# A change to a kernel

A Trainium2 kernel in Tile for eight cores. Each change is traced through the code before it is run; then its result is given, and at the end why.

## The inputs

From the reference program:

~~~python
kernel_name = 'mk_seq_postln_d1_jaxref_r4_e8e2b7'
~~~

The reference program's inputs, by name, type and shape, before any split over the cores:

~~~text
L0_attn_x: bfloat16 [8, 512, 256]
L0_attn_Wk: bfloat16 [256, 256]
L0_attn_Wq: bfloat16 [256, 256]
L0_attn_Wv: bfloat16 [256, 256]
L0_attn_Wo: bfloat16 [256, 256]
L0_attn_bo: bfloat16 [256]
L0_attn_kln_g: bfloat16 [16]
L0_attn_kln_b: bfloat16 [16]
L0_attn_qln_g: bfloat16 [16]
L0_attn_qln_b: bfloat16 [16]
L0_ffn_router_w: bfloat16 [8, 256]
L0_ffn_router_b: bfloat16 [8]
L0_ffn_temperature: bfloat16 [1]
L0_ffn_wg: bfloat16 [8, 256, 512]
L0_ffn_wp: bfloat16 [8, 256, 512]
L0_ffn_wo: bfloat16 [8, 512, 256]
~~~

## The kernel

This version passes the check below.

~~~python
import concourse.bass as bass
import concourse.tile as tile
from concourse import mybir
F32 = mybir.dt.float32
BF = mybir.dt.bfloat16
I32 = mybir.dt.int32
ALU = mybir.AluOpType
ACTF = mybir.ActivationFunctionType
AX = mybir.AxisListType
EPS = 1e-5
def input_shard_spec():
    return {"L0_attn_x": (("core_a", "core_b", "hbm"), None, None)}
def kernel(tc, ins, outs):
    nc = tc.nc
    out = outs[0]
    x_d = ins["L0_attn_x"]
    with (
        tc.sbuf_pool(name="const", bufs=1) as cp,
        tc.sbuf_pool(name="wts", bufs=1) as wp_,
        tc.sbuf_pool(name="act", bufs=1) as ap_,
        tc.sbuf_pool(name="work", bufs=3) as wk,
        tc.psum_pool(name="ps_s", bufs=2) as ps_s,
        tc.psum_pool(name="ps_a", bufs=1) as ps_a,
        tc.psum_pool(name="ps_m", bufs=1) as ps_m,
        tc.psum_pool(name="ps_o", bufs=2) as ps_o,
    ):
        nc.scalar.preload_act_table_set("natural_log_exp_and_others")
        x_tok = ap_.tile([128, 4, 256], BF, name="x_tok")
        Wsb = {n: wp_.tile([128, 2, 256], BF, name=f"sb_{n}") for n in ("Wk", "Wq", "Wv", "Wo")}
        def load_w(eng, n):
            eng.dma_start(out=Wsb[n][:], in_=ins["L0_attn_" + n].rearrange("(b p) e -> p b e", p=128))
        p4 = cp.tile([16, 4], BF, name="p4")
        def load_p(eng, i):
            n = ("qln_g", "qln_b", "kln_g", "kln_b")[i]
            eng.dma_start(out=p4[:, i:i + 1], in_=ins["L0_attn_" + n].rearrange("(d o) -> d o", o=1))
        for hf in range(2):
            nc.sync.dma_start(out=x_tok[:, 2 * hf:2 * hf + 2], in_=x_d[0, 256 * hf:256 * hf + 256].rearrange("(b p) e -> p b e", p=128))
        load_w(nc.scalar, "Wk")
        load_w(nc.scalar, "Wq")
        load_p(nc.sync, 0)
        load_p(nc.sync, 1)
        load_p(nc.scalar, 2)
        load_p(nc.scalar, 3)
        load_w(nc.sync, "Wv")
        load_w(nc.sync, "Wo")
        rwb = cp.tile([8, 256], BF, name="rwb")
        nc.sync.dma_start(out=rwb[:], in_=ins["L0_ffn_router_w"][:, :])
        bo_b = cp.tile([128, 256], BF, name="bo_b")
        nc.sync.dma_start(out=bo_b[:], in_=ins["L0_attn_bo"][:].partition_broadcast(128))
        rb_b = cp.tile([128, 8], BF, name="rb_b")
        nc.sync.dma_start(out=rb_b[:], in_=ins["L0_ffn_router_b"][:].partition_broadcast(128))
        tmp_b = cp.tile([128, 1], BF, name="tmp_b")
        nc.sync.dma_start(out=tmp_b[:], in_=ins["L0_ffn_temperature"][:].partition_broadcast(128))
        wg = [wp_.tile([128, 2, 2, 512], BF, name=f"wg{h}") for h in range(4)]
        wpj = [wp_.tile([128, 2, 2, 512], BF, name=f"wpj{h}") for h in range(4)]
        wo = [wp_.tile([128, 2, 4, 256], BF, name=f"wo{h}") for h in range(4)]
        for h in range(4):
            e = slice(2 * h, 2 * h + 2)
            nc.sync.dma_start(out=wg[h][:], in_=ins["L0_ffn_wg"][e].rearrange("e (k p) f -> p e k f", p=128))
        for h in range(4):
            e = slice(2 * h, 2 * h + 2)
            nc.sync.dma_start(out=wpj[h][:], in_=ins["L0_ffn_wp"][e].rearrange("e (k p) f -> p e k f", p=128))
            nc.sync.dma_start(out=wo[h][:], in_=ins["L0_ffn_wo"][e].rearrange("e (k p) f -> p e k f", p=128))
        ident = cp.tile([128, 128], BF, name="ident")
        nc.gpsimd.memset(ident[:], 0.0)
        nc.gpsimd.affine_select(out=ident[:], in_=ident[:], compare_op=ALU.not_equal, fill=1.0, base=0, pattern=[[-1, 128]], channel_multiplier=1)
        blk = cp.tile([128, 8, 16], BF, name="blk")
        nc.vector.memset(blk[:], 1.0 / 16)
        nc.gpsimd.affine_select(out=blk[:], in_=blk[:], compare_op=ALU.is_ge, fill=0.0, base=0, pattern=[[-16, 8], [0, 16]], channel_multiplier=1)
        nc.gpsimd.affine_select(out=blk[:], in_=blk[:], compare_op=ALU.is_ge, fill=0.0, base=15, pattern=[[16, 8], [0, 16]], channel_multiplier=-1)
        blk2 = blk[:].rearrange("p a b -> p (a b)")
        cen = cp.tile([128, 128], BF, name="cen")
        nc.vector.tensor_tensor(out=cen[:], in0=ident[:], in1=blk2, op=ALU.subtract)
        r16 = cp.tile([16, 8, 16], BF, name="r16")
        nc.vector.tensor_copy(r16[:], ident[0:16, 0:16].unsqueeze(1).to_broadcast([16, 8, 16]))
        epsc = cp.tile([128, 1], F32, name="epsc")
        nc.vector.memset(epsc[:], EPS)
        mhalf = cp.tile([128, 1], F32, name="mhalf")
        nc.vector.memset(mhalf[:], -0.5)
        onesf = cp.tile([128, 128], F32, name="onesf")
        nc.vector.memset(onesf[:], 1.0)
        va = ap_.tile([128, 4, 16, 17], BF, name="va")
        nc.gpsimd.memset(va[:], 1.0)
        e0 = cp.tile([128, 128], BF, name="e0")
        nc.gpsimd.memset(e0[:], 0.0)
        nc.gpsimd.memset(e0[0:1, :], 1.0)
        aTs = ap_.tile([128, 2, 512], BF, name="aTs")
        nc.gpsimd.memset(aTs[:], 0.0)
        identf = cp.tile([128, 128], F32, name="identf")
        nc.gpsimd.tensor_copy(identf[:], ident[:])
        xT = ap_.tile([128, 2, 512], BF, name="xT")
        WT = {n: wp_.tile([128, 2, 256], BF, name=f"T_{n}") for n in Wsb}
        def xT_part(k):
            pt = ps_a.tile([128, 512], BF, name="pt", tag="a")
            for b in range(4):
                nc.tensor.transpose(pt[:, b * 128:(b + 1) * 128], x_tok[:, b, k * 128:(k + 1) * 128], ident[:])
            (nc.scalar.copy if k else nc.vector.tensor_copy)(xT[:, k, :], pt[:])
        def wT_cen(n, cp_eng):
            pw = ps_m.tile([128, 512], F32, name="pw", tag="m")
            for k in range(2):
                for fb in range(2):
                    nc.tensor.matmul(pw[:, k * 256 + fb * 128:k * 256 + fb * 128 + 128], lhsT=Wsb[n][:, fb, k * 128:(k + 1) * 128], rhs=cen[:], start=True, stop=True, skip_group_check=True)
            cp_eng(WT[n][:].rearrange("p k f -> p (k f)"), pw[:])
        def wT_plain(n, cp_eng):
            pw = ps_m.tile([128, 512], BF, name="pwb", tag="m")
            for k in range(2):
                for fb in range(2):
                    nc.tensor.transpose(pw[:, k * 256 + fb * 128:k * 256 + fb * 128 + 128], Wsb[n][:, fb, k * 128:(k + 1) * 128], ident[:])
            cp_eng(WT[n][:].rearrange("p k f -> p (k f)"), pw[:])
        kT = [ap_.tile([128, 512], BF, name=f"kT{c}") for c in range(2)]
        qm = [ap_.tile([128, 4, 8, 128], BF, name=f"qm{c}") for c in range(2)]
        def qk_norm(t, n, c):
            pq = ps_s.tile([128, 2, 512], F32, name="pq", tag="s")
            for k in range(2):
                nc.tensor.matmul(pq[:, 0, :], lhsT=WT[n][:, k, c * 128:(c + 1) * 128], rhs=xT[:, k, :], start=(k == 0), stop=(k == 1))
            sq = wk.tile([128, 512], BF, name="sq")
            nc.scalar.activation(sq[:], pq[:, 0, :], ACTF.Square)
            nc.tensor.matmul(pq[:, 1, :], lhsT=blk2, rhs=sq[:], start=True, stop=True)
            rs = wk.tile([128, 512], F32, name="rs")
            nc.scalar.activation(rs[:], pq[:, 1, :], ACTF.Ln, bias=epsc[:])
            nc.scalar.activation(rs[:], rs[:], ACTF.Exp, scale=-0.5)
            qn = wk.tile([128, 512], BF, name="qn")
            nc.vector.tensor_tensor(out=qn[:], in0=pq[:, 0, :], in1=rs[:], op=ALU.mult)
            return qn
        def k_fin(c, kn):
            nc.vector.tensor_scalar(out=kT[c][:], in0=kn[:], scalar1=gb[:, 2:3], scalar2=gb[:, 3:4], op0=ALU.mult, op1=ALU.add)
        def q_fin(c, qn):
            qv = qn[:].rearrange("p (b i) -> p b i", b=4)
            for a in range(8):
                eng = nc.gpsimd if a in (3, 6, 7) else nc.vector
                eng.tensor_scalar(out=qm[c][:, :, a, :], in0=qv, scalar1=sc[:, a:a + 1], scalar2=bs[:, a:a + 1], op0=ALU.mult, op1=ALU.add)
        def v_part(b):
            pv = ps_a.tile([128, 256], F32, name="pv", tag="a")
            for k in range(2):
                nc.tensor.matmul(pv[:], lhsT=xT[:, k, b * 128:(b + 1) * 128], rhs=WT["Wv"][:, k, :], start=(k == 0), stop=(k == 1))
            (nc.vector.tensor_copy if b % 2 else nc.scalar.copy)(va[:, b, :, 0:16], pv[:].rearrange("p (h d) -> p h d", d=16))
        xT_part(0)
        xT_part(1)
        wT_cen("Wk", nc.vector.tensor_copy)
        wT_cen("Wq", nc.scalar.copy)
        gb = cp.tile([128, 4], F32, name="gb")
        pgb4 = ps_a.tile([128, 4], F32, name="pgb4", tag="a")
        nc.tensor.matmul(pgb4[:], lhsT=r16[:].rearrange("p a d -> p (a d)"), rhs=p4[:], start=True, stop=True)
        nc.vector.tensor_copy(gb[:], pgb4[:])
        sc = cp.tile([128, 8], F32, name="sc")
        bs = cp.tile([128, 8], F32, name="bs")
        nc.vector.tensor_scalar(out=sc[:], in0=blk[:, :, 0], scalar1=gb[:, 0:1], scalar2=None, op0=ALU.mult)
        nc.vector.tensor_scalar(out=bs[:], in0=blk[:, :, 0], scalar1=gb[:, 1:2], scalar2=None, op0=ALU.mult)
        kn = qk_norm(1, "Wk", 0)
        qn = qk_norm(0, "Wq", 0)
        k_fin(0, kn)
        q_fin(0, qn)
        wT_plain("Wv", nc.vector.tensor_copy)
        kn = qk_norm(1, "Wk", 1)
        qn = qk_norm(0, "Wq", 1)
        for b in range(4):
            v_part(b)
        k_fin(1, kn)
        q_fin(1, qn)
        wT_plain("Wo", nc.vector.tensor_copy)
        rwf = cp.tile([8, 256], F32, name="rwf")
        nc.gpsimd.tensor_copy(rwf[:], rwb[:])
        rwT = cp.tile([128, 2, 8], F32, name="rwT")
        itemp = cp.tile([128, 1], F32, name="itemp")
        nitemp = cp.tile([128, 1], F32, name="nitemp")
        rbt = cp.tile([128, 8], F32, name="rbt")
        srw = cp.tile([128, 8], F32, name="srw")
        def router_setup():
            prw = ps_a.tile([128, 2, 8], F32, name="prw", tag="a")
            for k in range(2):
                nc.tensor.transpose(prw[:, k, :], rwf[:, k * 128:(k + 1) * 128], identf[0:8, 0:8])
            nc.vector.tensor_copy(rwT[:], prw[:])
            psr = ps_a.tile([128, 8], F32, name="psr", tag="a")
            for k in range(2):
                nc.tensor.matmul(psr[:], lhsT=onesf[:], rhs=rwT[:, k, :], start=(k == 0), stop=(k == 1))
            nc.vector.tensor_copy(srw[:], psr[:])
            nc.vector.tensor_scalar(out=itemp[:], in0=tmp_b[:], scalar1=0.1, scalar2=None, op0=ALU.max)
            nc.vector.reciprocal(itemp[:], itemp[:])
            nc.vector.tensor_scalar(out=nitemp[:], in0=itemp[:], scalar1=-1.0, scalar2=None, op0=ALU.mult)
            nc.vector.tensor_scalar(out=rbt[:], in0=rb_b[:], scalar1=itemp[:], scalar2=None, op0=ALU.mult)
        x1 = ap_.tile([128, 4, 256], F32, name="x1")
        x1b = ap_.tile([128, 4, 256], BF, name="x1b")
        x1T = ap_.tile([128, 2, 512], BF, name="x1T")
        la = ap_.tile([128, 4, 8], F32, name="la")
        cm = ap_.tile([8, 4], F32, name="cm")
        IBS = (0, 1, 2, 3)
        banks = [(ib, cg, j) for ib in IBS for cg in range(4) for j in range(ib + 1)]
        units = [banks[i:i + 2] for i in range(0, len(banks), 2)]
        last_unit = {}
        for u, un in enumerate(units):
            for ib, cg, j in un:
                last_unit[ib, cg] = u
        Pt = {}
        def do_S(u):
            st = ps_s.tile([128, 2, 512], F32, name="st", tag="s")
            P = wk.tile([128, 2, 512], BF, name="P", tag="P", bufs=6)
            for i, (ib, cg, j) in enumerate(units[u]):
                c, hg = cg // 2, cg % 2
                nc.tensor.matmul(st[:, i, :], lhsT=kT[c][:, j * 128:(j + 1) * 128], rhs=qm[c][:, ib, 4 * hg:4 * hg + 4, :], start=True, stop=True)
            nc.scalar.activation(P[:], st[:], ACTF.Exp)
            for i, (ib, cg, j) in enumerate(units[u]):
                if j == ib:
                    pv = P[:, i, :].rearrange("p (h i) -> p h i", i=128)
                    nc.gpsimd.affine_select(out=pv, in_=pv, compare_op=ALU.is_ge, fill=0.0, base=0, pattern=[[0, 4], [1, 128]], channel_multiplier=-1)
                Pt[ib, cg, j] = P[:, i, :]
        po = {}
        def do_AV(ib, cg):
            if cg == 0:
                po[ib] = ps_o.tile([128, 16, 17], F32, name="po", tag="o")
            for a in range(4):
                h = 4 * cg + a
                for j in range(ib + 1):
                    nc.tensor.matmul(po[ib][:, h, :], lhsT=Pt[ib, cg, j][:, a * 128:(a + 1) * 128], rhs=va[:, j, h, :], start=(j == 0), stop=(j == ib), skip_group_check=True)
        ch = {}
        def ch0(ib):
            cs = slice(ib * 128, ib * 128 + 128)
            rc = wk.tile([128, 16], F32, name="rc")
            nc.vector.reciprocal(rc[:], po[ib][:, :, 16])
            at = wk.tile([128, 16, 16], BF, name="at")
            nc.vector.tensor_tensor(out=at[:], in0=po[ib][:, :, 0:16], in1=rc[:].unsqueeze(2).to_broadcast([128, 16, 16]), op=ALU.mult)
            py = ps_a.tile([128, 512], F32, name="py", tag="a")
            ch[ib, "py"] = py
            nc.tensor.matmul(py[:, 0:256], lhsT=ident[:], rhs=x_tok[:, ib, :], start=True, stop=False, skip_group_check=True)
            nc.tensor.matmul(py[:, 0:256], lhsT=ident[:], rhs=bo_b[:], start=False, stop=False, skip_group_check=True)
            for k in range(2):
                nc.tensor.matmul(py[:, 256 + k * 128:384 + k * 128], lhsT=ident[:], rhs=xT[:, k, cs], start=False, stop=False, skip_group_check=True)
                nc.tensor.matmul(py[:, 256 + k * 128:384 + k * 128], lhsT=bo_b[:, k * 128:(k + 1) * 128], rhs=e0[:], start=False, stop=False, skip_group_check=True)
            ch[ib, "at"] = at
        def ch1(ib):
            cs = slice(ib * 128, ib * 128 + 128)
            atv = ch[ib, "at"][:].rearrange("p h d -> p (h d)")
            pt = ps_o.tile([128, 2, 128], BF, name="ptt", tag="o")
            for k in range(2):
                nc.tensor.transpose(pt[:, k, :], atv[:, k * 128:(k + 1) * 128], ident[:])
            aT = wk.tile([128, 2, 128], BF, name="aT")
            nc.vector.tensor_tensor(out=aT[:], in0=pt[:], in1=aTs[:, :, cs], op=ALU.add)
            ch[ib, "aT"] = aT
        def ch2(ib):
            cs = slice(ib * 128, ib * 128 + 128)
            py, aT = ch[ib, "py"], ch[ib, "aT"]
            for k in range(2):
                for f in range(2):
                    nc.tensor.matmul(py[:, 256 + k * 128:384 + k * 128], lhsT=WT["Wo"][:, f, k * 128:(k + 1) * 128], rhs=aT[:, f, :], start=False, stop=(f == 1), skip_group_check=True)
            for f in range(2):
                nc.tensor.matmul(py[:, 0:256], lhsT=aT[:, f, :], rhs=WT["Wo"][:, f, :], start=False, stop=(f == 1), skip_group_check=True)
            yT = wk.tile([128, 2, 128], F32, name="yT")
            nc.scalar.copy(yT[:].rearrange("p k t -> p (k t)"), py[:, 256:512])
            ch[ib, "yT"] = yT
            st = wk.tile([128, 6], F32, name="bnst")
            nc.vector.bn_stats(out=st[:], in_=py[:, 0:256])
            mv = wk.tile([128, 2], F32, name="bnmv")
            nc.vector.bn_aggr(out=mv[:], in_=st[:])
            rs = wk.tile([128, 1], F32, name="bnrs")
            nc.vector.tensor_tensor(out=rs[:], in0=mv[:, 1:2], in1=epsc[:], op=ALU.add)
            nc.gpsimd.tensor_tensor(out=rs[:], in0=rs[:], in1=mhalf[:], op=ALU.pow)
            ch[ib, "mv"], ch[ib, "rs"] = mv, rs
        def ch3(ib):
            mv, rs, yT = ch[ib, "mv"], ch[ib, "rs"], ch[ib, "yT"]
            pr = ps_o.tile([128, 8], F32, name="pr", tag="o")
            for k in range(2):
                nc.tensor.matmul(pr[:], lhsT=yT[:, k, :], rhs=rwT[:, k, :], start=(k == 0), stop=(k == 1))
            nrs = wk.tile([128, 1], F32, name="nrs")
            nc.vector.tensor_tensor(out=nrs[:], in0=rs[:], in1=nitemp[:], op=ALU.mult)
            s0 = wk.tile([128, 8], F32, name="s0")
            nc.vector.scalar_tensor_tensor(out=s0[:], in0=srw[:], scalar=mv[:, 0:1], in1=pr[:], op0=ALU.mult, op1=ALU.subtract)
            s1 = wk.tile([128, 8], F32, name="s1")
            nc.vector.scalar_tensor_tensor(out=s1[:], in0=s0[:], scalar=nrs[:], in1=rbt[:], op0=ALU.mult, op1=ALU.add)
            mx = wk.tile([128, 1], F32, name="mx")
            nc.vector.tensor_reduce(out=mx[:], in_=s1[:], axis=AX.X, op=ALU.max, negate=True)
            ex = wk.tile([128, 8], F32, name="ex")
            es = wk.tile([128, 1], F32, name="es")
            nc.scalar.activation(ex[:], s1[:], ACTF.Exp, bias=mx[:], accum_out=es[:])
            nc.scalar.activation(es[:], es[:], ACTF.Ln)
            nc.vector.tensor_scalar(out=la[:, ib, :], in0=s1[:], scalar1=mx[:], scalar2=es[:], op0=ALU.add, op1=ALU.subtract)
            nc.vector.tensor_scalar(out=x1[:, ib, :], in0=ch[ib, "py"][:, 0:256], scalar1=mv[:, 0:1], scalar2=rs[:], op0=ALU.subtract, op1=ALU.mult)
            nc.gpsimd.tensor_copy(x1b[:, ib, :], x1[:, ib, :])
        def ch4(ib):
            cs = slice(ib * 128, ib * 128 + 128)
            pl = ps_o.tile([8, 128], F32, name="pl", tag="o")
            nc.tensor.transpose(pl[:], la[:, ib, :], identf[:])
            nc.vector.tensor_reduce(out=cm[:, ib:ib + 1], in_=pl[:], axis=AX.X, op=ALU.max)
            pt = ps_a.tile([128, 2, 128], BF, name="px1", tag="a")
            for k in range(2):
                nc.tensor.transpose(pt[:, k, :], x1b[:, ib, k * 128:(k + 1) * 128], ident[:])
            nc.vector.tensor_copy(x1T[:, :, cs], pt[:])
        rg = [ap_.tile([128, 8, 4, 128], BF, name=f"rg{b}") for b in range(4)]
        gq = []
        def g_mm(dst, b, e):
            for f in range(4):
                for k in range(2):
                    nc.tensor.matmul(dst[:, f * 128:(f + 1) * 128], lhsT=wg[e // 2][:, e % 2, k, f * 128:(f + 1) * 128], rhs=x1T[:, k, b * 128:b * 128 + 128], start=(k == 0), stop=(k == 1), skip_group_check=True)
        def g_one(b, e):
            pg = ps_m.tile([128, 512], F32, name="pg", tag="m")
            g_mm(pg, b, e)
            nc.vector.tensor_scalar(out=rg[b][:, e].rearrange("p f t -> p (f t)"), in0=pg[:], scalar1=0.0, scalar2=None, op0=ALU.max)
        def g_two(b, e):
            pg = ps_s.tile([128, 2, 512], F32, name="pg2", tag="s")
            g_mm(pg[:, 0], b, e)
            g_mm(pg[:, 1], b, e + 1)
            nc.scalar.activation(rg[b][:, e:e + 2].rearrange("p e f t -> p e (f t)"), pg[:], ACTF.Relu)
        def fill(n):
            while n > 0 and gq:
                b, e = gq[0]
                if n >= 2 and e % 2 == 0 and free_s[0] and turn[0] % 2 == 0:
                    g_two(b, e)
                    del gq[:2]
                    n -= 2
                else:
                    g_one(b, e)
                    del gq[0]
                    n -= 1
                turn[0] += 1
        free_s, turn = [False], [0]
        A = wk.tile([128, 4, 8], F32, name="A")
        G = wk.tile([128, 4, 8], BF, name="G")
        def row_sum():
            r = wk.tile([128, 4], F32, name="rsum")
            nc.vector.tensor_reduce(out=r[:], in_=A[:], axis=AX.X, op=ALU.add)
            return r
        def row_scale(r):
            nc.vector.reciprocal(r[:], r[:])
            nc.vector.tensor_tensor(out=A[:], in0=A[:], in1=r[:].unsqueeze(2).to_broadcast([128, 4, 8]), op=ALU.mult)
        def sink0():
            cmx = wk.tile([8, 1], F32, name="cmx")
            nc.vector.tensor_reduce(out=cmx[:], in_=cm[:], axis=AX.X, op=ALU.max)
            cmb = wk.tile([8, 128], F32, name="cmb")
            nc.vector.tensor_copy(cmb[:], cmx[:].to_broadcast([8, 128]))
            pc = ps_a.tile([128, 8], F32, name="pc", tag="a")
            nc.tensor.matmul(pc[:], lhsT=cmb[:], rhs=identf[0:8, 0:8], start=True, stop=True)
            nc.vector.tensor_tensor(out=la[:], in0=la[:], in1=pc[:].unsqueeze(1).to_broadcast([128, 4, 8]), op=ALU.subtract)
            nc.scalar.activation(A[:], la[:], ACTF.Exp)
        def sink_it(it):
            if it > 0:
                row_scale(row_sum())
            pcs = ps_a.tile([128, 8], F32, name="pcs", tag="a")
            for b in range(4):
                nc.tensor.matmul(pcs[:], lhsT=onesf[:], rhs=A[:, b, :], start=(b == 0), stop=(b == 3))
            rcs = wk.tile([128, 8], F32, name="rcs")
            nc.vector.reciprocal(rcs[:], pcs[:])
            nc.vector.tensor_tensor(out=A[:], in0=A[:], in1=rcs[:].unsqueeze(1).to_broadcast([128, 4, 8]), op=ALU.mult)
        def sink_end():
            r = row_sum()
            nc.vector.tensor_scalar(out=r[:], in0=r[:], scalar1=1e-8, scalar2=None, op0=ALU.add)
            row_scale(r)
            v8 = wk.tile([128, 4, 8], F32, name="v8")
            rep = wk.tile([128, 4, 8], F32, name="rep")
            vs = wk.tile([128, 4], F32, name="vs")
            for b in range(4):
                nc.vector.max(out=v8[:, b, :], in_=A[:, b, :])
            nc.vector.tensor_tensor(out=vs[:], in0=v8[:, :, 0], in1=v8[:, :, 1], op=ALU.add)
            nc.vector.tensor_scalar(out=vs[:], in0=vs[:], scalar1=1e-8, scalar2=None, op0=ALU.add)
            nc.vector.reciprocal(vs[:], vs[:])
            nc.vector.memset(v8[:, :, 2:8], -7.0)
            for b in range(4):
                nc.vector.match_replace(out=rep[:, b, :], in_to_replace=v8[:, b, :], in_values=A[:, b, :], imm_value=-1.0)
            nc.vector.tensor_scalar(out=rep[:], in0=rep[:], scalar1=0.0, scalar2=None, op0=ALU.is_lt)
            nc.vector.tensor_tensor(out=A[:], in0=A[:], in1=rep[:], op=ALU.mult)
            nc.vector.tensor_tensor(out=G[:], in0=A[:], in1=vs[:].unsqueeze(2).to_broadcast([128, 4, 8]), op=ALU.mult)
        xg = ap_.tile([128, 8, 2, 512], BF, name="xg")
        def gate_x(e):
            pgb = ps_a.tile([128, 512], F32, name="pgb", tag="a")
            for b in range(4):
                nc.tensor.matmul(pgb[:, b * 128:(b + 1) * 128], lhsT=G[:, b, e:e + 1].to_broadcast([128, 128]), rhs=ident[:], start=True, stop=True, skip_group_check=True)
            gbs = wk.tile([128, 512], BF, name="gbs")
            nc.scalar.copy(gbs[:], pgb[:])
            nc.vector.tensor_tensor(out=xg[:, e], in0=x1T[:], in1=gbs[:].unsqueeze(1).to_broadcast([128, 2, 512]), op=ALU.mult)
        hs = {}
        def p_two(b, e):
            pp = ps_s.tile([128, 2, 512], F32, name="pp", tag="s")
            for i in range(2):
                for f in range(4):
                    for k in range(2):
                        nc.tensor.matmul(pp[:, i, f * 128:(f + 1) * 128], lhsT=wpj[e // 2][:, i, k, f * 128:(f + 1) * 128], rhs=xg[:, e + i, k, b * 128:b * 128 + 128], start=(k == 0), stop=(k == 1), skip_group_check=True)
            h = wk.tile([128, 2, 4, 128], BF, name="h")
            nc.vector.tensor_tensor(out=h[:].rearrange("p e f t -> p e (f t)"), in0=rg[b][:, e:e + 2].rearrange("p e f t -> p e (f t)"), in1=pp[:], op=ALU.mult)
            hs[b, e] = h
        acc = {}
        fin = [ap_.tile([128, 256], BF, name=f"fin{b}") for b in range(4)]
        every = [ap_.tile([128, 8, 256], BF, name=f"every{b}") for b in range(4)]
        def down_two(b, e):
            if e == 0:
                acc[b] = ps_o.tile([128, 256], F32, name="acc", tag="o")
            for i in range(2):
                for f in range(4):
                    nc.tensor.matmul(acc[b][:], lhsT=hs[b, e][:, i, f, :], rhs=wo[e // 2][:, i, f, :], start=(e + i == 0 and f == 0), stop=(e + i == 7 and f == 3), skip_group_check=True)
        with tc.collective(replica_groups=[list(range(8))], shared_outs=[t[:] for t in every], sems=4) as cc:
            def finish_block(b):
                y = wk.tile([128, 256], F32, name="y2")
                nc.vector.scalar_tensor_tensor(out=y[:], in0=x1[:, b, :], scalar=2.0, in1=acc[b][:], op0=ALU.mult, op1=ALU.add)
                layernorm(nc, wk, y, fin[b][:], epsc, mhalf)
                cc.remote_dma_broadcast_einops(every[b][:], fin[b][:], remote_sem=cc.sems[b], repeat="R p f -> S p R f")
                cc.wait_inc(cc.sems[b], 16, acquire=[every[b][:]])
                nc.sync.dma_start(out=out[:, b * 128:(b + 1) * 128, :].rearrange("r p e -> p r e"), in_=every[b][:])
            with tc.manual_schedule(engines={mybir.EngineType.PE}):
                todo = {}
                def at_step(u, f, *a):
                    todo.setdefault(u, []).append((f, a))
                for (ib, cg), u in last_unit.items():
                    at_step(u + 2, do_AV, ib, cg)
                    if cg == 3:
                        at_step(u + 3, ch0, ib)
                        at_step(u + 3, ch1, ib)
                        at_step(u + 4, ch2, ib)
                        at_step(u + 5, ch3, ib)
                        at_step(u + 7, ch4, ib)
                        at_step(u + 8, gq.extend, [(ib, e) for e in range(8)])
                at_step(1, router_setup)
                n = len(units)
                for u in range(n + 8):
                    if u < n:
                        do_S(u)
                    else:
                        free_s[0] = True
                    for f, a in todo.get(u, ()):
                        f(*a)
                    fill(1 if u < n else 2)
                sink0()
                fill(2)
                for it in range(3):
                    sink_it(it)
                    fill(3)
                sink_end()
                fill(32)
                gate_x(0)
                gate_x(1)
                pend = None
                for b in range(4):
                    for e in range(0, 8, 2):
                        p_two(b, e)
                        if b == 0 and e < 6:
                            gate_x(e + 2)
                            gate_x(e + 3)
                        if pend:
                            down_two(*pend)
                            if pend[1] == 6:
                                finish_block(pend[0])
                        pend = (b, e)
                down_two(*pend)
                finish_block(3)
def layernorm(nc, wk, y, dst, epsc, mhalf):
    st = wk.tile([128, 6], F32, name="bnst")
    nc.vector.bn_stats(out=st[:], in_=y[:])
    mv = wk.tile([128, 2], F32, name="bnmv")
    nc.vector.bn_aggr(out=mv[:], in_=st[:])
    rs = wk.tile([128, 1], F32, name="bnrs")
    nc.vector.tensor_tensor(out=rs[:], in0=mv[:, 1:2], in1=epsc[:], op=ALU.add)
    nc.gpsimd.tensor_tensor(out=rs[:], in0=rs[:], in1=mhalf[:], op=ALU.pow)
    nc.vector.tensor_scalar(out=dst, in0=y[:], scalar1=mv[:, 0:1], scalar2=rs[:], op0=ALU.subtract, op1=ALU.mult)
~~~

## The check

Each version is built for the chip and then run in the instruction-level simulator with its race detector on. The run must end, and the outputs must be finite and agree with the reference within bounds. A version can fail by a data race, a semaphore race, a deadlock, NaN or inf, wrong values, a read of memory that it has not written, or a refusal by the build. The simulator fills memory that was never written with NaN and refuses most reads of bytes that still belong to an earlier tile. Tile gives a tile its slot at its first write; tiles of one tag take their slots in the order in which the code first writes them, while other ready work may be reordered; a deadlock over slots is found when the kernel is built. The race detector takes semaphore waits and drains, with what follows from them, as order. Queue order serves between TensorE's matmuls and transposes, except in the row-tile case below; on another engine it does not order a compute instruction's write after an earlier compute instruction's read, whatever the distance. It also counts as data races, when nothing orders them, two engines on one PSUM bank and 32-partition quadrant, reads included; two matmuls from different row tiles of one tiling mode into one bank and quadrant; and two Pool instructions in which different Q7 cores both read or both write the same 16 partitions, the cores being counted from each operand's start partition. A wait on an engine's compute instruction covers its earlier compute instructions. Most reads of SBUF or PSUM bytes last written under another tensor's name are refused, padding included.

## Change 1, to the kernel above

~~~diff
--- before.py
+++ after.py
@@ -23,6 +23,7 @@
         tc.psum_pool(name="ps_a", bufs=1) as ps_a,
         tc.psum_pool(name="ps_m", bufs=1) as ps_m,
         tc.psum_pool(name="ps_o", bufs=2) as ps_o,
+        tc.manual_schedule(engines={mybir.EngineType.PE, mybir.EngineType.DVE, mybir.EngineType.Activation, mybir.EngineType.Pool}),
     ):
         nc.scalar.preload_act_table_set("natural_log_exp_and_others")
         x_tok = ap_.tile([128, 4, 256], BF, name="x_tok")
@@ -61,46 +62,51 @@
             e = slice(2 * h, 2 * h + 2)
             nc.sync.dma_start(out=wpj[h][:], in_=ins["L0_ffn_wp"][e].rearrange("e (k p) f -> p e k f", p=128))
             nc.sync.dma_start(out=wo[h][:], in_=ins["L0_ffn_wo"][e].rearrange("e (k p) f -> p e k f", p=128))
+        warm = cp.tile([128, 512], BF, name="warm")
+        nc.vector.memset(warm[:], 0.0)
         ident = cp.tile([128, 128], BF, name="ident")
-        nc.gpsimd.memset(ident[:], 0.0)
-        nc.gpsimd.affine_select(out=ident[:], in_=ident[:], compare_op=ALU.not_equal, fill=1.0, base=0, pattern=[[-1, 128]], channel_multiplier=1)
+        nc.vector.memset(ident[:], 0.0)
         blk = cp.tile([128, 8, 16], BF, name="blk")
         nc.vector.memset(blk[:], 1.0 / 16)
+        nc.gpsimd.affine_select(out=ident[:], in_=ident[:], compare_op=ALU.not_equal, fill=1.0, base=0, pattern=[[-1, 128]], channel_multiplier=1)
         nc.gpsimd.affine_select(out=blk[:], in_=blk[:], compare_op=ALU.is_ge, fill=0.0, base=0, pattern=[[-16, 8], [0, 16]], channel_multiplier=1)
         nc.gpsimd.affine_select(out=blk[:], in_=blk[:], compare_op=ALU.is_ge, fill=0.0, base=15, pattern=[[16, 8], [0, 16]], channel_multiplier=-1)
         blk2 = blk[:].rearrange("p a b -> p (a b)")
+        epsc = cp.tile([128, 1], F32, name="epsc")
+        nc.vector.memset(epsc[:], EPS)
+        mhalf = cp.tile([128, 1], F32, name="mhalf")
+        nc.vector.memset(mhalf[:], -0.5)
+        va = ap_.tile([128, 4, 16, 17], BF, name="va")
+        nc.vector.memset(va[:, :, :, 16:17], 1.0)
+        onesf = cp.tile([128, 128], F32, name="onesf")
+        nc.vector.memset(onesf[:], 1.0)
+        e0 = cp.tile([128, 128], BF, name="e0")
+        nc.vector.memset(e0[:], 0.0)
+        nc.vector.memset(e0[0:1, :], 1.0)
         cen = cp.tile([128, 128], BF, name="cen")
         nc.vector.tensor_tensor(out=cen[:], in0=ident[:], in1=blk2, op=ALU.subtract)
         r16 = cp.tile([16, 8, 16], BF, name="r16")
         nc.vector.tensor_copy(r16[:], ident[0:16, 0:16].unsqueeze(1).to_broadcast([16, 8, 16]))
-        epsc = cp.tile([128, 1], F32, name="epsc")
-        nc.vector.memset(epsc[:], EPS)
-        mhalf = cp.tile([128, 1], F32, name="mhalf")
-        nc.vector.memset(mhalf[:], -0.5)
-        onesf = cp.tile([128, 128], F32, name="onesf")
-        nc.vector.memset(onesf[:], 1.0)
-        va = ap_.tile([128, 4, 16, 17], BF, name="va")
-        nc.gpsimd.memset(va[:], 1.0)
-        e0 = cp.tile([128, 128], BF, name="e0")
-        nc.gpsimd.memset(e0[:], 0.0)
-        nc.gpsimd.memset(e0[0:1, :], 1.0)
+        identf = cp.tile([128, 128], F32, name="identf")
+        nc.gpsimd.tensor_copy(identf[:], ident[:])
         aTs = ap_.tile([128, 2, 512], BF, name="aTs")
         nc.gpsimd.memset(aTs[:], 0.0)
-        identf = cp.tile([128, 128], F32, name="identf")
-        nc.gpsimd.tensor_copy(identf[:], ident[:])
         xT = ap_.tile([128, 2, 512], BF, name="xT")
         WT = {n: wp_.tile([128, 2, 256], BF, name=f"T_{n}") for n in Wsb}
+        pwarm = ps_o.tile([128, 512], F32, name="pwarm", tag="o")
+        for _ in range(5):
+            nc.tensor.matmul(pwarm[:], lhsT=warm[:, 0:128], rhs=warm[:], start=True, stop=True, skip_group_check=True)
         def xT_part(k):
             pt = ps_a.tile([128, 512], BF, name="pt", tag="a")
             for b in range(4):
                 nc.tensor.transpose(pt[:, b * 128:(b + 1) * 128], x_tok[:, b, k * 128:(k + 1) * 128], ident[:])
             (nc.scalar.copy if k else nc.vector.tensor_copy)(xT[:, k, :], pt[:])
-        def wT_cen(n, cp_eng):
+        def wT_cen(n):
             pw = ps_m.tile([128, 512], F32, name="pw", tag="m")
             for k in range(2):
                 for fb in range(2):
                     nc.tensor.matmul(pw[:, k * 256 + fb * 128:k * 256 + fb * 128 + 128], lhsT=Wsb[n][:, fb, k * 128:(k + 1) * 128], rhs=cen[:], start=True, stop=True, skip_group_check=True)
-            cp_eng(WT[n][:].rearrange("p k f -> p (k f)"), pw[:])
+            return pw
         def wT_plain(n, cp_eng):
             pw = ps_m.tile([128, 512], BF, name="pwb", tag="m")
             for k in range(2):
@@ -109,54 +115,81 @@
             cp_eng(WT[n][:].rearrange("p k f -> p (k f)"), pw[:])
         kT = [ap_.tile([128, 512], BF, name=f"kT{c}") for c in range(2)]
         qm = [ap_.tile([128, 4, 8, 128], BF, name=f"qm{c}") for c in range(2)]
-        def qk_norm(t, n, c):
-            pq = ps_s.tile([128, 2, 512], F32, name="pq", tag="s")
-            for k in range(2):
-                nc.tensor.matmul(pq[:, 0, :], lhsT=WT[n][:, k, c * 128:(c + 1) * 128], rhs=xT[:, k, :], start=(k == 0), stop=(k == 1))
+        nt = {}
+        def qk_mm(n, c, pq):
+            for k in range(2):
+                nc.tensor.matmul(pq, lhsT=WT[n][:, k, c * 128:(c + 1) * 128], rhs=xT[:, k, :], start=(k == 0), stop=(k == 1))
             sq = wk.tile([128, 512], BF, name="sq")
-            nc.scalar.activation(sq[:], pq[:, 0, :], ACTF.Square)
-            nc.tensor.matmul(pq[:, 1, :], lhsT=blk2, rhs=sq[:], start=True, stop=True)
+            nc.scalar.activation(sq[:], pq, ACTF.Square)
+            nt[n, c] = [pq, sq]
+        def qk_var(n, c, pv):
+            nc.tensor.matmul(pv, lhsT=blk2, rhs=nt[n, c][1][:], start=True, stop=True)
             rs = wk.tile([128, 512], F32, name="rs")
-            nc.scalar.activation(rs[:], pq[:, 1, :], ACTF.Ln, bias=epsc[:])
+            nc.scalar.activation(rs[:], pv, ACTF.Ln, bias=epsc[:])
             nc.scalar.activation(rs[:], rs[:], ACTF.Exp, scale=-0.5)
+            nt[n, c].append(rs)
+        def qk_mul(n, c):
+            pq, _, rs = nt[n, c]
             qn = wk.tile([128, 512], BF, name="qn")
-            nc.vector.tensor_tensor(out=qn[:], in0=pq[:, 0, :], in1=rs[:], op=ALU.mult)
-            return qn
-        def k_fin(c, kn):
-            nc.vector.tensor_scalar(out=kT[c][:], in0=kn[:], scalar1=gb[:, 2:3], scalar2=gb[:, 3:4], op0=ALU.mult, op1=ALU.add)
-        def q_fin(c, qn):
-            qv = qn[:].rearrange("p (b i) -> p b i", b=4)
-            for a in range(8):
-                eng = nc.gpsimd if a in (3, 6, 7) else nc.vector
+            nc.vector.tensor_tensor(out=qn[:], in0=pq, in1=rs[:], op=ALU.mult)
+            nt[n, c].append(qn)
+        def k_fin(c):
+            nc.vector.tensor_scalar(out=kT[c][:], in0=nt["Wk", c][3][:], scalar1=gb[:, 2:3], scalar2=gb[:, 3:4], op0=ALU.mult, op1=ALU.add)
+        def q_fin(c, heads, eng):
+            qv = nt["Wq", c][3][:].rearrange("p (b i) -> p b i", b=4)
+            for a in heads:
                 eng.tensor_scalar(out=qm[c][:, :, a, :], in0=qv, scalar1=sc[:, a:a + 1], scalar2=bs[:, a:a + 1], op0=ALU.mult, op1=ALU.add)
-        def v_part(b):
-            pv = ps_a.tile([128, 256], F32, name="pv", tag="a")
-            for k in range(2):
-                nc.tensor.matmul(pv[:], lhsT=xT[:, k, b * 128:(b + 1) * 128], rhs=WT["Wv"][:, k, :], start=(k == 0), stop=(k == 1))
-            (nc.vector.tensor_copy if b % 2 else nc.scalar.copy)(va[:, b, :, 0:16], pv[:].rearrange("p (h d) -> p h d", d=16))
+        def v_part(h):
+            pv = ps_s.tile([128, 2, 512], F32, name="pv", tag="s")
+            for i in range(2):
+                b = 2 * h + i
+                for k in range(2):
+                    nc.tensor.matmul(pv[:, i, 0:256], lhsT=xT[:, k, b * 128:(b + 1) * 128], rhs=WT["Wv"][:, k, :], start=(k == 0), stop=(k == 1))
+            nc.scalar.copy(va[:, 2 * h:2 * h + 2, :, 0:16], pv[:, :, 0:256].rearrange("p b (h d) -> p b h d", d=16))
+        gb = cp.tile([128, 4], F32, name="gb")
+        sc = cp.tile([128, 8], F32, name="sc")
+        bs = cp.tile([128, 8], F32, name="bs")
+        pw = wT_cen("Wk")
+        nc.vector.tensor_copy(WT["Wk"][:, 0, :], pw[:, 0:256])
+        nc.scalar.copy(WT["Wk"][:, 1, :], pw[:, 256:512])
         xT_part(0)
         xT_part(1)
-        wT_cen("Wk", nc.vector.tensor_copy)
-        wT_cen("Wq", nc.scalar.copy)
-        gb = cp.tile([128, 4], F32, name="gb")
+        pw = wT_cen("Wq")
+        nc.vector.tensor_copy(WT["Wq"][:, 0, :], pw[:, 0:256])
+        nc.scalar.copy(WT["Wq"][:, 1, :], pw[:, 256:512])
         pgb4 = ps_a.tile([128, 4], F32, name="pgb4", tag="a")
         nc.tensor.matmul(pgb4[:], lhsT=r16[:].rearrange("p a d -> p (a d)"), rhs=p4[:], start=True, stop=True)
+        pk0 = ps_s.tile([128, 2, 512], F32, name="pk0", tag="s")
+        pq0 = ps_s.tile([128, 2, 512], F32, name="pq0", tag="s")
+        qk_mm("Wk", 0, pk0[:, 0])
+        qk_mm("Wq", 0, pq0[:, 0])
         nc.vector.tensor_copy(gb[:], pgb4[:])
-        sc = cp.tile([128, 8], F32, name="sc")
-        bs = cp.tile([128, 8], F32, name="bs")
         nc.vector.tensor_scalar(out=sc[:], in0=blk[:, :, 0], scalar1=gb[:, 0:1], scalar2=None, op0=ALU.mult)
         nc.vector.tensor_scalar(out=bs[:], in0=blk[:, :, 0], scalar1=gb[:, 1:2], scalar2=None, op0=ALU.mult)
-        kn = qk_norm(1, "Wk", 0)
-        qn = qk_norm(0, "Wq", 0)
-        k_fin(0, kn)
-        q_fin(0, qn)
+        qk_var("Wk", 0, pk0[:, 1])
+        pk1 = ps_o.tile([128, 512], F32, name="pk1", tag="o")
+        qk_mm("Wk", 1, pk1[:])
+        qk_var("Wq", 0, pq0[:, 1])
+        pq1 = ps_a.tile([128, 512], F32, name="pq1", tag="a")
+        qk_mm("Wq", 1, pq1[:])
         wT_plain("Wv", nc.vector.tensor_copy)
-        kn = qk_norm(1, "Wk", 1)
-        qn = qk_norm(0, "Wq", 1)
-        for b in range(4):
-            v_part(b)
-        k_fin(1, kn)
-        q_fin(1, qn)
+        qk_mul("Wk", 0)
+        k_fin(0)
+        qk_mul("Wq", 0)
+        q_fin(0, (2, 3, 7), nc.gpsimd)
+        q_fin(0, (0, 1), nc.vector)
+        pkv = ps_o.tile([128, 512], F32, name="pkv", tag="o")
+        qk_var("Wk", 1, pkv[:])
+        v_part(0)
+        q_fin(0, (4, 5, 6), nc.vector)
+        qk_mul("Wk", 1)
+        pqv = ps_m.tile([128, 512], F32, name="pqv", tag="m")
+        qk_var("Wq", 1, pqv[:])
+        v_part(1)
+        k_fin(1)
+        qk_mul("Wq", 1)
+        q_fin(1, (2, 3, 7), nc.gpsimd)
+        q_fin(1, (0, 1, 4, 5, 6), nc.vector)
         wT_plain("Wo", nc.vector.tensor_copy)
         rwf = cp.tile([8, 256], F32, name="rwf")
         nc.gpsimd.tensor_copy(rwf[:], rwb[:])
@@ -183,7 +216,7 @@
         x1T = ap_.tile([128, 2, 512], BF, name="x1T")
         la = ap_.tile([128, 4, 8], F32, name="la")
         cm = ap_.tile([8, 4], F32, name="cm")
-        IBS = (0, 1, 2, 3)
+        IBS = (2, 0, 1, 3)
         banks = [(ib, cg, j) for ib in IBS for cg in range(4) for j in range(ib + 1)]
         units = [banks[i:i + 2] for i in range(0, len(banks), 2)]
         last_unit = {}
@@ -213,11 +246,13 @@
                     nc.tensor.matmul(po[ib][:, h, :], lhsT=Pt[ib, cg, j][:, a * 128:(a + 1) * 128], rhs=va[:, j, h, :], start=(j == 0), stop=(j == ib), skip_group_check=True)
         ch = {}
         def ch0(ib):
-            cs = slice(ib * 128, ib * 128 + 128)
             rc = wk.tile([128, 16], F32, name="rc")
             nc.vector.reciprocal(rc[:], po[ib][:, :, 16])
             at = wk.tile([128, 16, 16], BF, name="at")
             nc.vector.tensor_tensor(out=at[:], in0=po[ib][:, :, 0:16], in1=rc[:].unsqueeze(2).to_broadcast([128, 16, 16]), op=ALU.mult)
+            ch[ib, "at"] = at
+        def ch1(ib):
+            cs = slice(ib * 128, ib * 128 + 128)
             py = ps_a.tile([128, 512], F32, name="py", tag="a")
             ch[ib, "py"] = py
             nc.tensor.matmul(py[:, 0:256], lhsT=ident[:], rhs=x_tok[:, ib, :], start=True, stop=False, skip_group_check=True)
@@ -225,9 +260,6 @@
             for k in range(2):
                 nc.tensor.matmul(py[:, 256 + k * 128:384 + k * 128], lhsT=ident[:], rhs=xT[:, k, cs], start=False, stop=False, skip_group_check=True)
                 nc.tensor.matmul(py[:, 256 + k * 128:384 + k * 128], lhsT=bo_b[:, k * 128:(k + 1) * 128], rhs=e0[:], start=False, stop=False, skip_group_check=True)
-            ch[ib, "at"] = at
-        def ch1(ib):
-            cs = slice(ib * 128, ib * 128 + 128)
             atv = ch[ib, "at"][:].rearrange("p h d -> p (h d)")
             pt = ps_o.tile([128, 2, 128], BF, name="ptt", tag="o")
             for k in range(2):
@@ -236,14 +268,13 @@
             nc.vector.tensor_tensor(out=aT[:], in0=pt[:], in1=aTs[:, :, cs], op=ALU.add)
             ch[ib, "aT"] = aT
         def ch2(ib):
-            cs = slice(ib * 128, ib * 128 + 128)
             py, aT = ch[ib, "py"], ch[ib, "aT"]
             for k in range(2):
                 for f in range(2):
                     nc.tensor.matmul(py[:, 256 + k * 128:384 + k * 128], lhsT=WT["Wo"][:, f, k * 128:(k + 1) * 128], rhs=aT[:, f, :], start=False, stop=(f == 1), skip_group_check=True)
             for f in range(2):
                 nc.tensor.matmul(py[:, 0:256], lhsT=aT[:, f, :], rhs=WT["Wo"][:, f, :], start=False, stop=(f == 1), skip_group_check=True)
-            yT = wk.tile([128, 2, 128], F32, name="yT")
+            yT = wk.tile([128, 2, 128], F32, name="yT", bufs=2)
             nc.scalar.copy(yT[:].rearrange("p k t -> p (k t)"), py[:, 256:512])
             ch[ib, "yT"] = yT
             st = wk.tile([128, 6], F32, name="bnst")
@@ -259,30 +290,34 @@
             pr = ps_o.tile([128, 8], F32, name="pr", tag="o")
             for k in range(2):
                 nc.tensor.matmul(pr[:], lhsT=yT[:, k, :], rhs=rwT[:, k, :], start=(k == 0), stop=(k == 1))
+            nc.vector.tensor_scalar(out=x1[:, ib, :], in0=ch[ib, "py"][:, 0:256], scalar1=mv[:, 0:1], scalar2=rs[:], op0=ALU.subtract, op1=ALU.mult)
+            nc.gpsimd.tensor_copy(x1b[:, ib, :], x1[:, ib, :])
+            s0 = wk.tile([128, 8], F32, name="s0")
+            nc.vector.scalar_tensor_tensor(out=s0[:], in0=srw[:], scalar=mv[:, 0:1], in1=pr[:], op0=ALU.mult, op1=ALU.subtract)
             nrs = wk.tile([128, 1], F32, name="nrs")
             nc.vector.tensor_tensor(out=nrs[:], in0=rs[:], in1=nitemp[:], op=ALU.mult)
-            s0 = wk.tile([128, 8], F32, name="s0")
-            nc.vector.scalar_tensor_tensor(out=s0[:], in0=srw[:], scalar=mv[:, 0:1], in1=pr[:], op0=ALU.mult, op1=ALU.subtract)
             s1 = wk.tile([128, 8], F32, name="s1")
             nc.vector.scalar_tensor_tensor(out=s1[:], in0=s0[:], scalar=nrs[:], in1=rbt[:], op0=ALU.mult, op1=ALU.add)
             mx = wk.tile([128, 1], F32, name="mx")
             nc.vector.tensor_reduce(out=mx[:], in_=s1[:], axis=AX.X, op=ALU.max, negate=True)
+            ch[ib, "s1"], ch[ib, "mx"] = s1, mx
+        def ch4(ib):
+            cs = slice(ib * 128, ib * 128 + 128)
             ex = wk.tile([128, 8], F32, name="ex")
             es = wk.tile([128, 1], F32, name="es")
-            nc.scalar.activation(ex[:], s1[:], ACTF.Exp, bias=mx[:], accum_out=es[:])
+            nc.scalar.activation(ex[:], ch[ib, "s1"][:], ACTF.Exp, bias=ch[ib, "mx"][:], accum_out=es[:])
             nc.scalar.activation(es[:], es[:], ACTF.Ln)
-            nc.vector.tensor_scalar(out=la[:, ib, :], in0=s1[:], scalar1=mx[:], scalar2=es[:], op0=ALU.add, op1=ALU.subtract)
-            nc.vector.tensor_scalar(out=x1[:, ib, :], in0=ch[ib, "py"][:, 0:256], scalar1=mv[:, 0:1], scalar2=rs[:], op0=ALU.subtract, op1=ALU.mult)
-            nc.gpsimd.tensor_copy(x1b[:, ib, :], x1[:, ib, :])
-        def ch4(ib):
-            cs = slice(ib * 128, ib * 128 + 128)
+            ch[ib, "es"] = es
+            pt = ps_a.tile([128, 2, 128], BF, name="px1", tag="a")
+            for k in range(2):
+                nc.tensor.transpose(pt[:, k, :], x1b[:, ib, k * 128:(k + 1) * 128], ident[:])
+            nc.vector.tensor_copy(x1T[:, :, cs], pt[:])
+        def ch5(ib):
+            nc.vector.tensor_scalar(out=la[:, ib, :], in0=ch[ib, "s1"][:], scalar1=ch[ib, "mx"][:], scalar2=ch[ib, "es"][:], op0=ALU.add, op1=ALU.subtract)
+        def ch6(ib):
             pl = ps_o.tile([8, 128], F32, name="pl", tag="o")
             nc.tensor.transpose(pl[:], la[:, ib, :], identf[:])
             nc.vector.tensor_reduce(out=cm[:, ib:ib + 1], in_=pl[:], axis=AX.X, op=ALU.max)
-            pt = ps_a.tile([128, 2, 128], BF, name="px1", tag="a")
-            for k in range(2):
-                nc.tensor.transpose(pt[:, k, :], x1b[:, ib, k * 128:(k + 1) * 128], ident[:])
-            nc.vector.tensor_copy(x1T[:, :, cs], pt[:])
         rg = [ap_.tile([128, 8, 4, 128], BF, name=f"rg{b}") for b in range(4)]
         gq = []
         def g_mm(dst, b, e):
@@ -299,18 +334,16 @@
             g_mm(pg[:, 1], b, e + 1)
             nc.scalar.activation(rg[b][:, e:e + 2].rearrange("p e f t -> p e (f t)"), pg[:], ACTF.Relu)
         def fill(n):
-            while n > 0 and gq:
-                b, e = gq[0]
-                if n >= 2 and e % 2 == 0 and free_s[0] and turn[0] % 2 == 0:
+            for _ in range(n):
+                if not gq:
+                    return
+                b, e = gq.pop(0)
+                if late[0] and e % 2 == 0:
+                    gq.pop(0)
                     g_two(b, e)
-                    del gq[:2]
-                    n -= 2
                 else:
                     g_one(b, e)
-                    del gq[0]
-                    n -= 1
-                turn[0] += 1
-        free_s, turn = [False], [0]
+        late = [False]
         A = wk.tile([128, 4, 8], F32, name="A")
         G = wk.tile([128, 4, 8], BF, name="G")
         def row_sum():
@@ -361,7 +394,7 @@
             pgb = ps_a.tile([128, 512], F32, name="pgb", tag="a")
             for b in range(4):
                 nc.tensor.matmul(pgb[:, b * 128:(b + 1) * 128], lhsT=G[:, b, e:e + 1].to_broadcast([128, 128]), rhs=ident[:], start=True, stop=True, skip_group_check=True)
-            gbs = wk.tile([128, 512], BF, name="gbs")
+            gbs = wk.tile([128, 512], BF, name="gbs", bufs=2)
             nc.scalar.copy(gbs[:], pgb[:])
             nc.vector.tensor_tensor(out=xg[:, e], in0=x1T[:], in1=gbs[:].unsqueeze(1).to_broadcast([128, 2, 512]), op=ALU.mult)
         hs = {}
@@ -391,52 +424,53 @@
                 cc.remote_dma_broadcast_einops(every[b][:], fin[b][:], remote_sem=cc.sems[b], repeat="R p f -> S p R f")
                 cc.wait_inc(cc.sems[b], 16, acquire=[every[b][:]])
                 nc.sync.dma_start(out=out[:, b * 128:(b + 1) * 128, :].rearrange("r p e -> p r e"), in_=every[b][:])
-            with tc.manual_schedule(engines={mybir.EngineType.PE}):
-                todo = {}
-                def at_step(u, f, *a):
-                    todo.setdefault(u, []).append((f, a))
-                for (ib, cg), u in last_unit.items():
-                    at_step(u + 2, do_AV, ib, cg)
-                    if cg == 3:
-                        at_step(u + 3, ch0, ib)
-                        at_step(u + 3, ch1, ib)
-                        at_step(u + 4, ch2, ib)
-                        at_step(u + 5, ch3, ib)
-                        at_step(u + 7, ch4, ib)
-                        at_step(u + 8, gq.extend, [(ib, e) for e in range(8)])
-                at_step(1, router_setup)
-                n = len(units)
-                for u in range(n + 8):
-                    if u < n:
-                        do_S(u)
-                    else:
-                        free_s[0] = True
-                    for f, a in todo.get(u, ()):
-                        f(*a)
-                    fill(1 if u < n else 2)
-                sink0()
-                fill(2)
-                for it in range(3):
-                    sink_it(it)
-                    fill(3)
-                sink_end()
-                fill(32)
-                gate_x(0)
-                gate_x(1)
-                pend = None
-                for b in range(4):
-                    for e in range(0, 8, 2):
-                        p_two(b, e)
-                        if b == 0 and e < 6:
-                            gate_x(e + 2)
-                            gate_x(e + 3)
-                        if pend:
-                            down_two(*pend)
-                            if pend[1] == 6:
-                                finish_block(pend[0])
-                        pend = (b, e)
-                down_two(*pend)
-                finish_block(3)
+            todo = {}
+            def at_step(u, f, *a):
+                todo.setdefault(u, []).append((f, a))
+            n = len(units)
+            for (ib, cg), u in last_unit.items():
+                at_step(u + 2, do_AV, ib, cg)
+                if cg == 3:
+                    for i, f in enumerate((ch0, ch1, ch2, None, ch3, ch4, ch5, ch6)):
+                        if f:
+                            at_step(u + 2 + i, f, ib)
+                    at_step(u + 8, gq.extend, [(ib, e) for e in range(8)])
+            at_step(2, router_setup)
+            for u in range(n + 9):
+                if u < n:
+                    do_S(u)
+                else:
+                    late[0] = True
+                for f, a in todo.get(u, ()):
+                    f(*a)
+                fill(1)
+            sink0()
+            fill(1)
+            for it in range(3):
+                sink_it(it)
+                fill(1)
+            sink_end()
+            fill(len(gq) // 2 - 2)
+            gate_x(0)
+            fill(1)
+            gate_x(1)
+            fill(1)
+            gate_x(2)
+            gate_x(3)
+            pend = None
+            for b in range(4):
+                for e in range(0, 8, 2):
+                    p_two(b, e)
+                    if b == 0 and e < 4:
+                        gate_x(e + 4)
+                        gate_x(e + 5)
+                    if pend:
+                        down_two(*pend)
+                        if pend[1] == 6:
+                            finish_block(pend[0])
+                    pend = (b, e)
+            down_two(*pend)
+            finish_block(3)
 def layernorm(nc, wk, y, dst, epsc, mhalf):
     st = wk.tile([128, 6], F32, name="bnst")
     nc.vector.bn_stats(out=st[:], in_=y[:])
~~~

### Trace

1. Hunks in order.
 - `tc.manual_schedule(engines={PE, DVE, Activation, Pool})` now wraps the whole kernel; before, it held PE only, over the last part.
 - Setup: `warm` and `pwarm` (tag "o") added; memsets move to DVE; `va` is set only in column 16.
 - `qk_norm` is split into `qk_mm`, `qk_var`, `qk_mul`. Tiles `pk0`, `pq0` are on "s", `pk1`, `pkv` on "o", `pq1` on "a", `pqv` on "m"; `v_part` moves to "s".
 - `IBS` becomes `(2, 0, 1, 3)`.
 - The `py` matmuls move from `ch0` to `ch1`. The router chain spreads over `ch3` to `ch6`. `yT` and `gbs` get `bufs=2`.
 - `fill`, the step table and the `gate_x` order are rewritten.

2. PSUM space. The "s" tile takes 4096 bytes per partition, so two slots are 4 banks. "a" has 1, "m" 1 and "o" 2. The total is 8 of 8, unchanged. SBUF gains `warm` (1 KiB) and loses one slot each of `yT` (1 KiB) and `gbs` (1 KiB), so there is no growth.

3. Are the new initial writes complete? `va[:, :, :, 16:17]` is set to 1.0, and the two `v_part` calls write columns 0:16 for b = 0,1 and 2,3. All 17 columns exist before `do_AV`. `warm` is set before the five matmuls. `ident` is zeroed by DVE before Pool's `affine_select`, and `cen` reads it afterwards. `pwarm` is written and never read, so it holds its slot only until its last matmul.

4. Do the setup tiles fit their slots in code order?
 - "s": `pk0` and `pq0` fill both slots. `v_part(0)` comes after `qk_mul("Wk", 0)` and `qk_mul("Wq", 0)`, their last reads.
 - "a": two `pt`, then `pgb4`, whose only read `nc.vector.tensor_copy(gb[:], pgb4[:])` precedes `pq1`. The last read of `pq1` is `qk_mul("Wq", 1)`, ahead of `router_setup`.
 - "o": `pwarm`, `pk1`, `pkv`; at most two are live at once.
 - "m": the copies out of `pw` and `pwb` precede each next tile.
 - The fourth `rs`, `sq` and `qn` (bufs 3) each come after the last reader of the first.
 Setup closes without a cycle.

5. The step table with the new `IBS`. Banks: ib 2 has 4×3 = 12 (numbers 0–11), ib 0 has 4 (12–15), ib 1 has 8 (16–23), ib 3 has 16 (24–39). That is 40 banks and 20 units. Last units at cg 3: ib 2 at 5, ib 0 at 7, ib 1 at 11, ib 3 at 19.
 The functions run at u+2+i over `(ch0, ch1, ch2, None, ch3, ch4, ch5, ch6)`:
 - ib 2: ch0 7, ch1 8, ch2 9, ch3 11, ch4 12, ch5 13, ch6 14.
 - ib 0: ch0 9, ch1 10, ch2 11, ch3 13, ch4 14, ch5 15, ch6 16.
 - ib 1: ch0 13, ch1 14, ch2 15, ch3 17, ch4 18.
 - ib 3: ch0 21, ch1 22, up to ch6 at 28, the last trip of `range(n + 9)`.

6. Tag "o" on this table. `po[2]` lives 3–7, `ptt` of 2 is at 8, `po[0]` lives 8–9, `ptt` of 0 is at 10, and `po[1]` lives 10–13 beside `pr` at 11 and 13. Then `pl` and `ptt` at 14 and `po[3]` over 15–21 beside short tiles. Never more than two are live. "P" has 6 slots; a bank of cg 0 of ib 3 is made in unit 12 and read at 15, so no P tile lives six units.

7. Tag "a", one slot. `py` is first written in `ch1` and last read in `ch3` by `in0=ch[ib, "py"][:, 0:256]`, the `x1` line. Lifetimes: `py` of ib 2 spans steps 8–11, and `py` of ib 0 is first written at step 10. Can the slot be free at step 10? PE reaches the first matmul of `ch1(0)` and needs the slot; the remaining reader of the old tile is the `x1` line of `ch3(2)` at step 11.

8. Could DVE run that `x1` line early? Its data are `py`, `mv` and `rs`, all made by step 9, so free ordering would save it. But DVE is now in the manual schedule, so its code order stands. At step 10, `ch1(0)` puts `nc.vector.tensor_tensor(out=aT[:], in0=pt[:], ...)` on DVE ahead of the step-11 line. That add needs the `ptt` transposes, which PE has behind the `py` matmuls of ib 0. The circle: PE's `py(0)` waits for the slot, the slot for DVE's `x1(2)`, `x1(2)` sits behind DVE's `aT(0)`, and `aT(0)` needs PE transposes behind `py(0)`. Nothing breaks it.

9. A second instance: `ch4(2)` at step 12 writes `px1` on "a", while `py` of ib 0 is read until `ch3(0)` at step 13. On PE, `px1` also precedes the `pr` matmuls of `ch3(0)`. With the old order `(0, 1, 2, 3)`, last units are 1, 5, 11, 19; `ch4(0)` would be at 8, ahead of `ch1(1)` in the same step, so the single slot would be enough. The new order puts ib 0 only two units after ib 2, and that makes the overlap.

10. Remaining places. `fill` pops a pair only at even e, and each block queues eight entries, so the second pop always has one. The four gates ahead of `p_two(0, 0)` cover e 0–3, and the loop adds 4–7 in time. `acc[1]` starts after `finish_block(0)`. `yT` of ib 0 at step 11 follows `ch3(2)` in that step, which leaves a slot. No other fault appears.

11. Weighing. The slot cycle on tag "a" follows from code order on PE and DVE and does not depend on timing. It would be found while the slots are being given out, before any simulation. The forecast is a deadlock at build, resting on `manual_schedule` keeping DVE and PE in written order.

Verdict before the run: it deadlocks (chance of passing: 4 in 100).

### Result

The version deadlocked.

~~~text
concourse.bass_interp.DeadlockException: Deadlock detected!
Tile py_545 (needed by I-546, InstMatmult from kernel.py::258) is waiting for a slot of tag 'a' of pool 'ps_a' (bufs=1); all of that tag's slots are held by py_485.
If the tiles on a line above must be live at the same time, raise bufs= for their tag or give some of them another tag.
Core 0, ins I-547, InstMatmult from kernel.py::259 deadlocked waiting for instruction I-546, InstMatmult from kernel.py::258 to start in instruction I-547
Core 0, ins I-548, InstMatmult from kernel.py::261 deadlocked waiting for instruction I-547, InstMatmult from kernel.py::259 to start in instruction I-548
Core 0, ins I-549, InstMatmult from kernel.py::262 deadlocked waiting for instruction I-547, InstMatmult from kernel.py::259 to start in instruction I-549
Core 0, ins I-549, InstMatmult from kernel.py::262 deadlocked waiting for instruction I-548, InstMatmult from kernel.py::261 to start in instruction I-549
Core 0, ins I-550, InstMatmult from kernel.py::261 deadlocked waiting for instruction I-547, InstMatmult from kernel.py::259 to start in instruction I-550
Core 0, ins I-550, InstMatmult from kernel.py::261 deadlocked waiting for instruction I-549, InstMatmult from kernel.py::262 to start in instruction I-550
Core 0, ins I-551, InstMatmult from kernel.py::262 deadlocked waiting for instruction I-547, InstMatmult from kernel.py::259 to start in instruction I-551
Core 0, ins I-551, InstMatmult from kernel.py::262 deadlocked waiting for instruction I-549, InstMatmult from kernel.py::262 to start in instruction I-551
Core 0, ins I-551, InstMatmult from kernel.py::262 deadlocked waiting for instruction I-550, InstMatmult from kernel.py::261 to start in instruction I-551
Core 0, ins I-553, InstMatmult from kernel.py::266 deadlocked waiting for instruction I-551, InstMatmult from kernels/tile_own_2
~~~

## Trying a fix

Steps 7 to 9 found it: py_485 is block 2's `py`, py_545 block 0's, and I-546 the first `ch1(0)` matmul. Block 1 would overlap block 0 likewise. The `py` to `px1` spans must follow one another; PSUM is full, so later steps serve. The log is cut.

~~~diff
--- before.py
+++ after.py
@@ -432,8 +432,9 @@
                 at_step(u + 2, do_AV, ib, cg)
                 if cg == 3:
+                    late_by = 2 if ib in (0, 1) else 0
                     for i, f in enumerate((ch0, ch1, ch2, None, ch3, ch4, ch5, ch6)):
                         if f:
-                            at_step(u + 2 + i, f, ib)
-                    at_step(u + 8, gq.extend, [(ib, e) for e in range(8)])
+                            at_step(u + 2 + i + (late_by if i else 0), f, ib)
+                    at_step(u + 8 + late_by, gq.extend, [(ib, e) for e in range(8)])
             at_step(2, router_setup)
             for u in range(n + 9):
~~~

Tag "a" now serves block 2 at steps 8 to 12, block 0 at 12 to 16, block 1 at 16 to 20 and block 3 from 22; in shared steps `ch4` of the earlier block is entered first. `ch0` stays, so `po` is freed as before, and `at` has three slots. The queue extensions at 17 and 21 follow their `ch4`, and 8 entries remain after step 28, as before. A fault hidden behind the deadlock is the main risk; passing is likely. Chance of passing: 85 in 100.

The patched version passed the check.

The run confirms that the delays clear the deadlock with `IBS` kept; the patched version was not run on a chip. It cures the fault, giving up part of the overlap: after `ch0`, blocks 0 and 1 run two steps later. "Block 1 would overlap block 0 likewise" is false of the failing version: there `ch4(0)` and `ch1(1)` share step 14, `ch4(0)` first. Only block 0's delay makes block 1's necessary. The constant 2 was chosen for this `IBS`; another order needs its spans counted again.

## Why change 1 failed

The rule that decides the case: a slot is handed on only after the old tile's last reader, so under written order on PE and DVE that reader must not stand behind work that needs the new tile. It comes from slot release together with `tc.manual_schedule` over both engines.

Before the change the order 0, 1, 2, 3 put `ch4` of each block ahead of the next block's `py`, and manual order held PE alone.

On a chip. The build stops while the instructions are being ordered, so no program exists and nothing reaches a chip.

The trace in hindsight. The forecast was right. Step 8 decided it, by setting DVE's written order against PE's transposes. The step table, its last trip 28 and the "o" lifetimes recount as written.

Step 8 took it as given that the manual schedule holds DVE in code order; that rule is not printed. The message settles the waiting tile, the tag and the holder, and fits that reading, though it is cut before any line that names a DVE instruction.

Step 9's second instance, `px1` of ib 2 against `py` of ib 0, is absent from the patched version: both are at step 12, and `ch4` of ib 2 is entered ahead of `ch1` of ib 0.

To carry over. When a change reorders blocks in a staged table or fixes more engines to written order, list for each tag the number of its slots and the step of each tile's first write and last use. Where more tiles would be live than there are slots, look for a first write that needs a slot whose release stands behind work depending on that write.
